# Filler matmuls on the tensor engine around the idle stretches of the GIN kernel: start, end of the first block, layer 0, and the batch-norm waits

A Trainium2 kernel in raw Bass, reviewed for correctness before it was run.

## The reference

~~~python
import numpy as np
import jax
import jax.numpy as jnp
def _softmax(x, axis=-1):
    return jax.nn.softmax(x, axis=axis)
def _gelu(x):
    return jax.nn.gelu(x, approximate=True)
def _silu(x):
    return jax.nn.silu(x)
def _sigmoid(x):
    return jax.nn.sigmoid(x)
def _layernorm(x, axis=-1, eps=1e-05):
    m = jnp.mean(x, axis=axis, keepdims=True)
    v = jnp.var(x, axis=axis, keepdims=True)
    return (x - m) / jnp.sqrt(v + eps)
def _scatter_add(tgt, idx, src, axis=0):
    return tgt.at[idx].add(src)
def _segment_sum(src, seg, n):
    return jax.ops.segment_sum(src, seg, n)
kernel_name = 'mk_gnn_preln_d1_gnn_r32_9c816e'
def setup_inputs(seed: int=0):
    np.random.seed(seed)
    _w = jnp.asarray
    def _rec_inputs():
        import jax
        import jax.numpy as jnp
        _gk = jax.random.key(seed)
        x = -0.0003713 + 1 * jax.random.normal(jax.random.fold_in(_gk, 1), (3125, 128), jnp.float32)
        _s = jax.random.randint(jax.random.fold_in(_gk, 2), (50000,), 0, 3125, jnp.int32)
        _d = jax.random.randint(jax.random.fold_in(_gk, 3), (50000,), 0, 3125, jnp.int32)
        _loop = jnp.arange(3125, dtype=jnp.int32)
        src = jnp.concatenate([_s, _d, _loop])
        dst = jnp.concatenate([_d, _s, _loop])
        _o = jnp.argsort(dst, stable=True)
        src = src[_o]
        dst = dst[_o]
        edge_attr_16 = jax.random.uniform(jax.random.fold_in(_gk, 11), (103125, 16), jnp.float32, 0.0, 1)
        return (x, src, dst, edge_attr_16)
    x, src, dst, edge_attr_16 = _rec_inputs()
    def _L0_gnn_setup():
        import jax, jax.numpy as jnp
        import numpy as np
        N_NODES = 3125
        N_EDGES = 50000
        EMB = 128
        EDGE_F = 16
        BN_EPS = 1e-05
        def _gin_conv(x, src, dst, edge_attr, w1, b1, bn_w, bn_b, w2, b2, ew, eb):
            edge_emb = edge_attr @ ew.T + eb
            n = x.shape[0]
            agg_x = jax.ops.segment_sum(x[src], dst, num_segments=n) + x
            agg_e = jax.ops.segment_sum(edge_emb, dst, num_segments=n) + eb
            h = jnp.concatenate([agg_x, agg_e], axis=1)
            h = h @ w1.T + b1
            mean = jnp.mean(h, axis=0)
            var = jnp.mean((h - mean) ** 2, axis=0)
            h = (h - mean) * jax.lax.rsqrt(var + BN_EPS) * bn_w + bn_b
            h = jax.nn.relu(h)
            return h @ w2.T + b2
        key = jax.random.key(seed)
        ks = jax.random.split(key, 12)
        s = 0.05
        x = jax.random.normal(ks[0], (N_NODES, EMB), jnp.float32)
        edge_attr = jax.random.uniform(ks[1], (N_EDGES, EDGE_F), jnp.float32)
        edge_index = jax.random.randint(ks[2], (2, N_EDGES), 0, N_NODES, jnp.int32)
        W1 = jax.random.normal(ks[3], (5, 2 * EMB, 2 * EMB), jnp.float32) * s
        B1 = jax.random.normal(ks[4], (5, 2 * EMB), jnp.float32) * s
        BNW = jax.random.uniform(ks[5], (5, 2 * EMB), jnp.float32, 0.5, 1.5)
        BNB = jax.random.normal(ks[6], (5, 2 * EMB), jnp.float32) * s
        W2 = jax.random.normal(ks[7], (5, EMB, 2 * EMB), jnp.float32) * s
        B2 = jax.random.normal(ks[8], (5, EMB), jnp.float32) * s
        EW = jax.random.normal(ks[9], (5, EMB, EDGE_F), jnp.float32) * s
        EB = jax.random.normal(ks[10], (5, EMB), jnp.float32) * s
        return {'x': x, 'edge_attr': edge_attr, 'W1': W1, 'B1': B1, 'BNW': BNW, 'BNB': BNB, 'W2': W2, 'B2': B2, 'EW': EW, 'EB': EB, 'edge_index': edge_index}
    _L0_gnn_all = _L0_gnn_setup()
    _L0_gnn_in = {k: v for k, v in _L0_gnn_all.items() if k in ('W1', 'B1', 'BNW', 'BNB', 'W2', 'B2', 'EW', 'EB')}
    del _L0_gnn_all
    return {'x': x, 'src': src, 'dst': dst, 'edge_attr_16': edge_attr_16, 'L0_gnn_W1': _L0_gnn_in['W1'], 'L0_gnn_B1': _L0_gnn_in['B1'], 'L0_gnn_BNW': _L0_gnn_in['BNW'], 'L0_gnn_BNB': _L0_gnn_in['BNB'], 'L0_gnn_W2': _L0_gnn_in['W2'], 'L0_gnn_B2': _L0_gnn_in['B2'], 'L0_gnn_EW': _L0_gnn_in['EW'], 'L0_gnn_EB': _L0_gnn_in['EB']}
def reference(x, src, dst, edge_attr_16, L0_gnn_W1, L0_gnn_B1, L0_gnn_BNW, L0_gnn_BNB, L0_gnn_W2, L0_gnn_B2, L0_gnn_EW, L0_gnn_EB):
    import jax
    import jax.numpy as jnp
    def _L0_gnn_ref(x, edge_attr, W1, B1, BNW, BNB, W2, B2, EW, EB, edge_index):
        import jax, jax.numpy as jnp
        import numpy as np
        N_NODES = 3125
        N_EDGES = 50000
        EMB = 128
        EDGE_F = 16
        BN_EPS = 1e-05
        def _gin_conv(x, src, dst, edge_attr, w1, b1, bn_w, bn_b, w2, b2, ew, eb):
            edge_emb = edge_attr @ ew.T + eb
            n = x.shape[0]
            agg_x = jax.ops.segment_sum(x[src], dst, num_segments=n) + x
            agg_e = jax.ops.segment_sum(edge_emb, dst, num_segments=n) + eb
            h = jnp.concatenate([agg_x, agg_e], axis=1)
            h = h @ w1.T + b1
            mean = jnp.mean(h, axis=0)
            var = jnp.mean((h - mean) ** 2, axis=0)
            h = (h - mean) * jax.lax.rsqrt(var + BN_EPS) * bn_w + bn_b
            h = jax.nn.relu(h)
            return h @ w2.T + b2
        src, dst = (edge_index[0], edge_index[1])
        h = x
        for l in range(5):
            h = _gin_conv(h, src, dst, edge_attr, W1[l], B1[l], BNW[l], BNB[l], W2[l], B2[l], EW[l], EB[l])
            if l < 4:
                h = jax.nn.relu(h)
        return h
    edge_index = jnp.stack([src, dst])
    h = jnp.maximum(_layernorm(x, axis=-1), 0.0)
    x = x + _L0_gnn_ref(h, edge_attr_16, L0_gnn_W1, L0_gnn_B1, L0_gnn_BNW, L0_gnn_BNB, L0_gnn_W2, L0_gnn_B2, L0_gnn_EW, L0_gnn_EB, edge_index)
    return x
_drawn_inputs = setup_inputs
def setup_inputs(seed=0):
    import zlib
    import numpy as np
    out = dict(_drawn_inputs(seed))
    spreads = {}
    factors = {}
    for name, (base, spread) in spreads.items():
        noise = np.random.default_rng([zlib.crc32(name.encode()), seed]).standard_normal(out[name].shape)
        drawn = base * np.exp(spread * noise) if base else spread * noise
        out[name] = jnp.asarray(drawn.astype(out[name].dtype))
    for name, factor in factors.items():
        out[name] = (out[name] * factor).astype(out[name].dtype)
    return out
~~~

## The kernel before

This version passed the check below.

Parts that the change does not touch are left out, as marked.

~~~python
import concourse.bass as bass
from concourse import mybir
from contextlib import ExitStack
P = 128
N_NODES, D = 3125, 128
N_EDGES, EDGE_F = 103125, 16
HID = 2 * D
LAYERS = 5
EPS = 1e-5
NODE_TILES = -(-N_NODES // P)
LAST_ROWS = N_NODES - (NODE_TILES - 1) * P
REC = 1 + EDGE_F
GW = 3
SG = 6
SC = SG * GW
COLS = 25 * 7 * SC
STRIPS = COLS // SC
GROUPS = COLS // GW
CHUNKS = 7
CW = COLS // CHUNKS
CSTRIPS = CW // SC
WIN_G = P
WIN = 2 * P
STEP = 8
AW = NODE_TILES * GW
AP = AW + 1
SLOTS = 2
DST_SLOTS = 2
CNT_BANKS = 3
FIRSTS = -(-N_EDGES // WIN) - 1
LIN = (FIRSTS + 1) * WIN
PAIRS = LIN + WIN
FAR = 1 << 20
STRIPS0, GB = 10, 126
BLOCK0 = STRIPS0 * SG
BLOCKS = 1 + -(-(GROUPS - BLOCK0) // GB)
KEYG = BLOCK0 + (BLOCKS - 1) * GB
CHUNK_GROUPS = GROUPS // CHUNKS
OV = 2
KEYS = KEYG + OV * CHUNKS
ROW_TILES = 33
RUN = 11
TILES = ROW_TILES * NODE_TILES
STEPS = -(-(-(-N_EDGES // P)) // RUN)
DW = 40
LEAD = 6
ATTR_PARTS = [(k, min(k + 2, NODE_TILES)) for k in range(0, NODE_TILES, 2)]
X_PARTS = ((0, 6), (6, 12), (12, 18), (18, 25))
DST_ROWS = (13, 12)
ORDER = -(-N_EDGES // P)
SELF_TILE = TILES
BATCH = 5
PAD_TILES = TILES + NODE_TILES
BATCHES = PAD_TILES // BATCH
UNITS = -(-NODE_TILES // 4)
UW = 4 * P
TERMS = 6
SK = TERMS * REC
PIECES = 2
UPPER = 64
LW = 504
WIDTHS = [min(LW, N_NODES - c * LW) for c in range(CHUNKS)]
LN_SCALE = 1024.0
TOP = 2.0 ** 14
ALU = mybir.AluOpType
ACT = mybir.ActivationFunctionType
F32, BF16, FP16, I32 = mybir.dt.float32, mybir.dt.bfloat16, mybir.dt.float16, mybir.dt.int32
AX = mybir.AxisListType
W1A, W2T, B1, BNW, BNB, B2 = 0, 256, 512, 514, 516, 518
WP_COLS = 646
W1B, EWB = 0, 256
MP_COLS = 256 + SK
PLUS1, S_A, S_B, M_A, M_B, EPSC, ZERO, STACK = 0, 1, 2, 3, 4, 5, 6, 8
C_COLS = STACK + SK
ds = bass.ds
STAGE, DST_AT, TAB_AT, X_AT, ATTR_AT = 616, 1640, 1706, 1772, 2028
SUMS_AT, SQUARES_AT, SHIFT_AT, NORM_AT = 7, 20, 34, 36
PICK_AT, OV_KEYS_AT, CHECK_AT = 32, 45, 74
PAIR = 2
OV_AT = (56, 60, 74, 98, 124, 148, 170)
ATTR_AHEAD, X_EVERY, STARTS_AFTER = 12, 2, 24
SPARE_ROWS, LO_AT = 6, 2250
AGG0_AT, AGG0_SPAN = 68, 106
class Steps:
    def __init__(self, engine, sem, base=0):
        self.engine, self.sem, self.base, self.n = engine, sem, base, 0
    def then(self, ins):
        self.n += 1
        ins.then_inc(self.sem, 1)
        self.engine.wait_ge(self.sem, self.base + self.n)
# ... lines 91 to 119 left out
def last_step(c):
    return max(i for i in range(STEPS) if window_of(i, 0) < (c + 1) * CW)
def step_strip(i):
    return max(i - LEAD, 0)
# ... lines 124 to 128 left out
def gin_program(nc, x, first, dst_lin, pair_lin, order, dst_win, src, dst, attr, consts, wpack, mpack, out, rest_dram, starts, picks):
    assert COLS % CHUNKS == 0 and CW % SC == 0 and CHUNKS % 2 == 1 and UNITS % 2 == 1
    assert SG * AW <= 512 and PAD_TILES % BATCH == 0 and TILES * P >= N_EDGES and STEPS * RUN <= TILES
    with ExitStack() as whole:
        def sem(name):
            return whole.enter_context(nc.semaphore(name))
        def sb(ctx, name, shape, dt):
            return ctx.enter_context(nc.sbuf_tensor(name, shape, dt))
        banks = [whole.enter_context(nc.psum_tensor(f"bank{i}", [P, 512], F32)) for i in range(8)]
        adj_t = sb(whole, "adj", [P, NODE_TILES * COLS], BF16)
        adj = adj_t[:, :].rearrange("p (k c) -> p k c", k=NODE_TILES)
        hp_t = sb(whole, "h_pieces", [P, NODE_TILES * PIECES * D], FP16)
        hp = hp_t[:, :].rearrange("p (k s f) -> p k s f", k=NODE_TILES, s=PIECES)
        h1 = sb(whole, "h1", [P, 2, COLS], F32)
        agg0 = h1[:, 1, :]
# ... lines 144 to 151 left out
        def half_of(s):
            return hp[UPPER * s:UPPER * s + LAST_ROWS, NODE_TILES - 1, 0, :]
        def pieces_of(k):
            return range(PIECES if k < NODE_TILES - 1 else 1)
        def units(view, u):
            return view[:, 4 * u:min(4 * u + 4, NODE_TILES)]
        def rest_view(c, w):
            return h1[:, 0, :].bitcast(BF16)[:, ds(c * (2 * LW), w)]
        l_c = sem("consts_loaded")
        l_wp = sem("weights_loaded")
# ... lines 162 to 166 left out
        def edge_weight_product(pe, bank):
            return nc.tensor.matmul(bank[0:SK, 0:HID], mp[:, EWB:EWB + SK], mp[:, W1B:W1B + HID], start=True, stop=True,
                                    skip_group_check=True)
        def edge_weight_pieces(V, steps, mt, bank):
# ... lines 171 to 176 left out
        with ExitStack() as ctx:
# ... lines 178 to 181 left out
            iota_a = sb(ctx, "iota_a", [P, AP], BF16)
            iota_lo = sb(ctx, "iota_lo", [P, P], BF16)
            diag_a = sb(ctx, "diag_a", [SK, SK], BF16)
            diag_b = sb(ctx, "diag_b", [SK, SK], BF16)
# ... lines 186 to 210 left out
            key_lo = carve(KEYS * 2).rearrange("p (g t) -> p g t", t=2)
            sums = agg0[0:REC, 0:CW]
            at = CW
            dst_oh = agg0[:, at:at + DST_SLOTS * RUN * DW].rearrange("p (b x) -> p b x", b=DST_SLOTS)
            at += DST_SLOTS * RUN * DW
            piece = agg0[0:SK, at:at + CW // 2].bitcast(BF16)
            at += CW // 2
            iota_d = agg0[:, at:at + DW]
            assert at + DW <= 4 * CW and LO_AT >= 5 * CW
            at = LO_AT + PAIR * SG * P // 2
            ov_st = agg0[:, at:at + OV * AW // 2].bitcast(BF16)
# ... lines 222 to 340 left out
            with nc.Block() as block:
                @block.sync
                def _(sp):
# ... lines 344 to 399 left out
                    for c in range(CHUNKS):
# ... lines 401 to 403 left out
                        sp.dma_start(adj[UPPER:UPPER + LAST_ROWS, NODE_TILES - 1, c * CW:(c + 1) * CW],
                                     adj[0:LAST_ROWS, NODE_TILES - 1, c * CW:(c + 1) * CW]).then_inc(s_copy, 16)
                    sp.wait_ge(s_copy, 16 * CHUNKS)
                @block.gpsimd
                def _(pool):
# ... lines 409 to 421 left out
                    nc.gpsimd.iota(iota_d, [[1, DW]], base=0, channel_multiplier=0,
                                   allow_small_or_imprecise_dtypes=True).then_inc(s_iota, 1)
                    pool.wait_ge(s_ident0, 1)
                    nc.gpsimd.affine_select(out=ident[:, :], in_=ident[:, :], compare_op=ALU.not_equal, fill=1.0,
# ... lines 426 to 478 left out
                def _(dve):
                    V = nc.vector
# ... lines 481 to 538 left out
                    def one_hots(n, g, tiles):
                        if n >= SLOTS:
                            dve.wait_ge(s_cnt, last_counted(n - SLOTS) + 1)
                        equal(lo_oh[n % SLOTS][:, 0:tiles * P], iota_lo, key_lo[:, g:g + tiles], P, tiles)
                        equal(a_oh[n % SLOTS][:, 0:tiles * AP], iota_a, key_a[:, g:g + tiles], AP, tiles).then_inc(s_oh, 1)
                    dve.wait_ge(s_first, 16)
# ... lines 545 to 557 left out
                    steps.then(last)
                    dve.wait_ge(s_iota, 1)
                    dst_one_hots(0)
                    dst_one_hots(1)
# ... lines 562 to 571 left out
                    for u in range(STRIPS):
# ... lines 573 to 603 left out
                        if (u - NORM_AT - 6) % 4 == 0 and 0 <= i < UNITS - 1:
                            dve.wait_ge(s_hi, i + 1)
                            V.tensor_tensor(units(hp, i)[:, :, 1, :], units(x_st, i), units(hp, i)[:, :, 0, :],
                                            ALU.subtract).then_inc(hp_done, 1)
                        if u == NORM_AT + 4 * UNITS + 2:
# ... lines 609 to 634 left out
                    edge_weight_pieces(V, steps, mt0, stack_ps)
                @block.tensor
                def _(pe):
                    def transpose_keys(bank, at, st, n):
                        return nc.tensor.matmul(bank[:, at:at + n], st, ident[0:n, 0:n], start=(at == 0), stop=True,
                                                skip_group_check=True)
                    def transposes(b):
                        pe.wait_ge(s_key, 2 * b + 2)
                        if b >= 2:
                            pe.wait_ge(s_kout, 2 * b - 2)
                        bank = agg0_ps[b % 2]
                        if b < BLOCKS:
                            transpose_keys(bank, 0, lo_st(b), in_block(b))
# ... lines 648 to 653 left out
                    def counts(n, batch, first, tiles, own=None):
# ... lines 655 to 659 left out
                        for g in range(tiles):
                            last = nc.tensor.matmul(cnt_ps[n % CNT_BANKS][:, g * AW:(g + 1) * AW], lo[:, g * P:(g + 1) * P],
                                                    a[:, g * AP:g * AP + AW], start=(g == 0), stop=True,
                                                    skip_group_check=True)
                        if own is not None:
                            to = cnt_ps[n % CNT_BANKS][:, 0:SG * AW].rearrange("p (g k m) -> p g k m", g=SG, m=GW)
                            for k in range(own * SC // P, min((own * SC + SC - 1) // P, NODE_TILES - 1) + 1):
                                at = SC + own * SC - k * P
                                last = nc.tensor.matmul(to[:, :, k, :], ident, ident_pad[:, at:at + SC], start=False, stop=True,
                                                        skip_group_check=True)
                        last.then_inc(s_cnt, 1)
                    def attr_step(i):
                        pe.wait_ge(s_doh, i + 1)
                        k = i // 3
                        for m, (a, _) in enumerate(ATTR_PARTS):
                            if i == 3 * a:
                                pe.wait_ge(s_attr[m], 16)
                        for q in range(RUN):
                            t = (i % 3) * RUN + q
                            c0 = window_of(i, q)
                            for c in range(CHUNKS):
                                a, b = max(c0, c * CW), min(c0 + DW, (c + 1) * CW)
                                if a >= b:
                                    continue
                                opens = c not in begun
                                if opens:
                                    begun.add(c)
                                    if c >= 2:
                                        pe.wait_ge(s_sums, c - 1)
                                last = nc.tensor.matmul(att_ps[c % 2][0:REC, a - c * CW:b - c * CW],
                                                        attr_i[:, k, t * REC:(t + 1) * REC],
                                                        dst_oh[:, i % DST_SLOTS, q * DW + a - c0:q * DW + b - c0],
                                                        start=opens, stop=True, skip_group_check=True)
                        last.then_inc(s_step, 1)
                        for c in range(CHUNKS):
                            if i == last_step(c):
                                pe.sem_inc(s_att, 1)
                    begun = set()
                    pe.wait_ge(s_ident, 1)
                    for i in range(LEAD):
                        attr_step(i)
                    transposes(0)
                    for u in range(STRIPS):
                        for c in range(CHUNKS):
                            if u == OV_AT[c]:
                                counts(overflow_at(c), overflow_batch(c), 0, OV)
                        for b in range(1, BLOCKS):
                            if u == keys_strip(b) + 1:
                                transposes(b)
                        if u == OV_KEYS_AT + 1:
                            transposes(BLOCKS)
                        counts(strip_at(u), batch_at(u), u % PAIR * SG, SG, u)
                        if u + LEAD < STEPS:
                            attr_step(u + LEAD)
                        for c in range(CHUNKS):
                            if u == step_strip(last_step(c)) + 2:
                                pe.wait_ge(s_sums, c + 1)
                                if c >= 1:
                                    pe.wait_ge(s_s6, c)
                                stack(CW).then_inc(s_stk, 1)
                            if u == step_strip(last_step(c)) + 4:
                                pe.wait_ge(s_diag_m, 1)
                                pe.wait_ge(s_pc, 2 * c + 1)
                                take_off(diag_a, CW).then_inc(s_stk, 1)
                            if u == step_strip(last_step(c)) + 6:
                                pe.wait_ge(s_pc, 2 * c + 2)
                                take_off(diag_b, CW).then_inc(s_stk, 1)
                        if u == CHECK_AT + 6:
                            pe.wait_ge(s_bad, 1)
                            pe.wait_ge(s_s6, CHUNKS)
                            nc.tensor.matmul(stack_ps[0:1, 0:1], bad[:, 4:5], ones[:, :], start=True, stop=True,
                                             skip_group_check=True).then_inc(s_all, 1)
                        for c, k in agg0_steps(u):
                            if k == 0:
                                pe.wait_ge(s_ov, OV * (c + 1))
                                pe.wait_ge(hp_done, UNITS)
                                if c >= 2:
                                    pe.wait_ge(s_agg0_ev, c - 1)
                            if k == NODE_TILES - 1:
                                pe.wait_ge(s_copy, 16 * (c + 1))
                            last = agg0_products(k, c, agg0_ps[c % 2], k == NODE_TILES - 1)
                            if k == NODE_TILES - 1:
                                last.then_inc(s_agg0, 1)
                    c = CHUNKS - 1
                    pe.wait_ge(l_mp, 16)
                    pe.wait_ge(s_flag, 1)
                    edge_weight_product(pe, stack_ps).then_inc(m_ps, 1)
                    pe.wait_ge(s_ov, OV * CHUNKS)
                    pe.wait_ge(s_agg0_ev, c - 1)
                    for k in range(NODE_TILES):
                        if k == NODE_TILES - 1:
                            pe.wait_ge(s_copy, 16 * CHUNKS)
                        last = agg0_products(k, c, agg0_ps[c % 2], k == NODE_TILES - 1)
                    last.then_inc(s_agg0, 1)
                @block.scalar
                def _(act):
                    def keys_out(b):
                        act.wait_ge(s_tr, b + 1)
                        for n, out in enumerate((key_lo, key_a)):
                            if b < BLOCKS:
                                src_ps = agg0_ps[b % 2][:, n * GB:n * GB + in_block(b)]
                                nc.scalar.activation(out[:, base_of(b):base_of(b) + in_block(b)],
                                                     src_ps.unsqueeze(2).to_broadcast([P, in_block(b), 2]),
                                                     ACT.Copy).then_inc(s_kout, 1)
                            else:
                                src_ps = agg0_ps[b % 2][:, n * GB:n * GB + OV * CHUNKS].rearrange("p (i c) -> p c i", i=OV)
                                nc.scalar.activation(out[:, KEYG:KEYG + OV * CHUNKS].rearrange("p (c i) t -> p c i t", i=OV),
                                                     src_ps.unsqueeze(3).to_broadcast([P, CHUNKS, OV, 2]),
                                                     ACT.Copy).then_inc(s_kout, 1)
                    def normalise(k):
                        nc.scalar.activation(x_st[:, k, :], x_st[:, k, :], ACT.Relu, bias=ln_shift[:, k:k + 1],
                                             scale=ln_rstd[:, k:k + 1]).then_inc(s_y, 1)
                    def high_piece(i):
                        act.wait_ge(s_y, min(4 * i + 4, NODE_TILES))
                        nc.scalar.activation(units(hp, i)[:, :, 0, :], units(x_st, i), ACT.Copy).then_inc(s_hi, 1)
                    def chunk_out(c):
                        act.wait_ge(s_agg0, c + 1)
                        if c == 5:
                            act.wait_ge(s_cnt, strip_at(STRIPS - 1) + 1)
                        nc.scalar.activation(agg0[:, c * CW:(c + 1) * CW], agg0_ps[c % 2][:, 0:CW],
                                             ACT.Copy).then_inc(s_agg0_ev, 1)
                    keys_out(0)
                    for u in range(STRIPS):
# ... lines 783 to 798 left out
                        for c in range(CHUNKS):
                            at = u - step_strip(last_step(c))
                            if at == 1:
                                act.wait_ge(s_att, c + 1)
                                if c >= 1:
                                    act.wait_ge(s_stk, 3 * c - 2)
                                nc.scalar.activation(sums, att_ps[c % 2][0:REC, 0:CW], ACT.Copy).then_inc(s_sums, 1)
                            if at == 3:
                                if c == 0:
                                    act.wait_ge(l_c, 16)
                                act.wait_ge(s_stk, 3 * c + 1)
                                stacked_out(piece, CW).then_inc(s_pc, 1)
                            if at == 5:
                                act.wait_ge(s_stk, 3 * c + 2)
                                stacked_out(piece, CW).then_inc(s_pc, 1)
                            if at == 7:
                                act.wait_ge(s_stk, 3 * c + 3)
                                stacked_out(s6[:, c * CW:(c + 1) * CW], CW).then_inc(s_s6, 1)
                        for k in ln_tiles(u, SUMS_AT):
                            for j, (a, _) in enumerate(X_PARTS):
# ... lines 819 to 879 left out
            GCHAIN = 3
            with nc.If(general > 0):
                with nc.Block() as block:
                    @block.sync
                    def _(sp):
# ... lines 885 to 900 left out
                        sp.wait_ge(s_gcopy, 16)
                        sp.dma_start(adj[UPPER:UPPER + LAST_ROWS, NODE_TILES - 1, :],
                                     adj[0:LAST_ROWS, NODE_TILES - 1, :]).then_inc(s_gcopy, 16)
                        sp.wait_ge(s_gcopy, 32)
                        with sp.Fori(0, CHUNKS) as c:
                            with sp.Fori(0, NODE_TILES) as k:
                                sp.wait_ge(s_gfree, c * NODE_TILES + k + 1)
                                sp.dma_start(rest_view(0, CW), rest_dram[:, ds(k * COLS + c * CW, CW)]).then_inc(s_gload, 16)
                    @block.gpsimd
                    def _(pool):
# ... lines 911 to 915 left out
                    def _(dve):
                        V = nc.vector
                        dve.wait_ge(s_gset, 1)
                        with dve.Fori(0, STRIPS) as u:
                            with dve.Fori(0, BATCHES) as t:
# ... lines 921 to 932 left out
                                steps.then(last)
                                equal(g_lo, iota_lo, g_klo, P, BATCH)
                                equal(g_a, iota_a, g_ka.rearrange("p g j t -> p (g j) t"), AP, SG * BATCH)
                                V.tensor_tensor(g_dst.rearrange("p (j w) -> p j w", j=BATCH),
# ... lines 937 to 949 left out
                            dve.wait_ge(s_gst, (u + 1) * 16)
                    @block.tensor
                    def _(pe):
                        def batch(u, t, first_batch):
                            pe.wait_ge(s_goh, u * BATCHES + t + 1)
                            for g in range(SG):
                                for j in range(BATCH):
                                    n = g * BATCH + j
                                    nc.tensor.matmul(cnt_ps[0][:, g * AW:(g + 1) * AW], g_lo[:, j * P:(j + 1) * P],
                                                     g_a[:, n * AP:n * AP + AW], start=(first_batch and n == 0),
                                                     stop=(j == BATCH - 1), skip_group_check=True)
                            for j in range(BATCH):
                                last = nc.tensor.matmul(att_ps[0][0:REC, 0:SC], g_attr[:, j * REC:(j + 1) * REC],
                                                        g_dst[:, j * SC:(j + 1) * SC], start=(first_batch and j == 0),
                                                        stop=(j == BATCH - 1), skip_group_check=True)
# ... lines 965 to 979 left out
                        with pe.Fori(0, CHUNKS) as c:
                            for k in range(NODE_TILES):
                                agg0_products(k, c, agg0_ps[0], False)
                            for k in range(NODE_TILES):
                                pe.wait_ge(s_gload, (c * NODE_TILES + k + 1) * 16)
                                for s in pieces_of(k):
                                    last = nc.tensor.matmul(agg0_ps[0][:, 0:CW], hp[:, k, s, :], rest_view(0, CW), start=False,
                                                            stop=(k == NODE_TILES - 1))
                                last.then_inc(s_gfree, 1)
                            pe.wait_ge(s_gfree, (c + 1) * NODE_TILES + 1)
                            nc.tensor.sem_inc(s_gagg, 1)
                            pe.wait_ge(s_gagg_ev, c + 1)
                    @block.scalar
                    def _(act):
                        with act.Fori(0, STRIPS) as u:
                            act.wait_ge(s_gcnt, (u + 1) * BATCHES)
                            nc.scalar.activation(out_view(u), bank_view(0), ACT.Copy)
                            nc.scalar.activation(sums[:, 0:SC], att_ps[0][0:REC, 0:SC], ACT.Copy).then_inc(s_gev, 1)
                            act.wait_ge(s_gstack, 3 * u + 1)
                            stacked_out(piece[:, 0:SC], SC).then_inc(s_gpc, 1)
# ... lines 1000 to 1003 left out
                        with act.Fori(0, CHUNKS) as c:
                            act.wait_ge(s_gagg, c + 1)
                            nc.scalar.activation(agg0[:, ds(c * CW, CW)], agg0_ps[0][:, 0:CW], ACT.Copy).then_inc(s_gagg_ev, 1)
        with ExitStack() as ctx:
            aggT = sb(ctx, "aggT", [P, LW], F32)
            uw = sb(ctx, "bound_parts", [P, HID], F32)
            mt = uw[0:SK, :]
# ... lines 1011 to 1018 left out
            x_res = hp_t[:, 0:2 * NODE_TILES * D].bitcast(F32).rearrange("p (k f) -> p k f", k=NODE_TILES)
            agg_ps, w2_ps = banks[0:2], banks[2:4]
            w1_ps = [banks[4:6], banks[6:8]]
            l_x = sem("residual_loaded")
# ... lines 1023 to 1046 left out
            BN_STEPS = 4
            WSTEPS, M_STEPS = 16, 4
# ... lines 1049 to 1060 left out
            def hp_view(u, piece):
                k, r = tiles_of(u), rows_of(u)
                return hp[0:r, u * 4:u * 4 + k, piece, :]
            def sums_of(c):
                return aggT[:, 0:WIDTHS[c]] if c < CHUNKS - 1 else row[:, 0, 0:WIDTHS[c]]
            def later(l):
                return not (isinstance(l, int) and l == 0)
            with nc.Block() as block:
                @block.sync
                def _(sp):
                    def load_layer(l):
                        sp.wait_ge(hp_done, (l + 1) * UNITS)
                        sp.dma_start(mp, mpack[ds(l, 1)].rearrange("a p c -> (a p) c")).then_inc(l_mp, 16)
                        sp.dma_start(wp[:, :], wpack[ds(l, 1)].rearrange("a p c -> (a p) c")).then_inc(l_wp, 16)
                        with sp.If(general > 0):
                            for c, w in enumerate(WIDTHS):
                                with sp.Fori(0, NODE_TILES) as k:
                                    sp.wait_ge(rest_free, ((l - 1) * CHUNKS + c) * NODE_TILES + k + 1)
                                    sp.dma_start(rest_view(c, w), rest_dram[:, ds(k * COLS + c * LW, w)]
                                                 ).then_inc(rest_loaded, 16)
                    with sp.Fori(1, LAYERS) as l:
                        load_layer(l)
                    sp.wait_ge(agg_done, (LAYERS - 1) * CHUNKS)
                    sp.dma_start(x_res, x.rearrange("p (k f) -> p k f", k=NODE_TILES)).then_inc(l_x, 16)
                    for u in range(UNITS):
                        sp.wait_ge(o_done, u + 1)
                        if u < UNITS - 1:
                            sp.dma_start(out[u * UW:(u + 1) * UW, :].rearrange("(k p) f -> p k f", p=P),
                                         unit_view(1, u)).then_inc(o_st, 16)
                        else:
                            sp.dma_start(out[u * UW:N_NODES, :], aggT[0:LAST_ROWS, D:2 * D]).then_inc(o_st, 16)
                    sp.wait_ge(o_st, 16 * UNITS)
                @block.tensor
                def _(pe):
                    def aggregate(l, c, b):
                        n, w = (l - 1) * CHUNKS + c, WIDTHS[c]
                        if c >= 2:
                            pe.wait_ge(agg_ev, n - 1)
                        def products(k, stop):
                            for s in pieces_of(k):
                                last = nc.tensor.matmul(agg_ps[b][:, 0:w], hp[:, k, s, :], adj[:, k, c * LW:c * LW + w],
                                                        start=(k == 0 and s == 0), stop=stop and s == pieces_of(k)[-1])
                            return last
                        for k in range(NODE_TILES - 1):
                            if c == 0 and k % 4 == 0:
                                pe.wait_ge(hp_done, l * UNITS + k // 4 + 1)
                            products(k, False)
                        if c == 0:
                            pe.wait_ge(hp_done, (l + 1) * UNITS)
                        with pe.If(general > 0):
                            for k in range(NODE_TILES):
                                pe.wait_ge(rest_loaded, (n * NODE_TILES + k + 1) * 16)
                                for s in pieces_of(k):
                                    last = nc.tensor.matmul(agg_ps[b][:, 0:w], hp[:, k, s, :], rest_view(c, w),
                                                            start=False, stop=False)
                                last.then_inc(rest_free, 1)
                            products(NODE_TILES - 1, True).then_inc(agg_done, 1)
                        with pe.Else():
                            products(NODE_TILES - 1, True).then_inc(agg_done, 1)
                    def hidden(l, c, b):
                        w = WIDTHS[c]
                        if c == 0:
# ... lines 1123 to 1126 left out
                        for h in range(2):
                            nc.tensor.matmul(w1_ps[b][h][:, 0:w], m6[:, h * P:(h + 1) * P], s6[:, c * LW:c * LW + w],
                                             start=True, stop=False)
                        if later(l):
                            pe.wait_ge(agg_ev, (l - 1) * CHUNKS + c + 1)
                        sums_in = sums_of(c) if later(l) else agg0[:, c * LW:c * LW + w]
                        for h in range(2):
                            nc.tensor.matmul(w1_ps[b][h][:, 0:w], wp[:, W1A + h * P:W1A + (h + 1) * P], sums_in,
                                             start=False, stop=True).then_inc(w1_done, 1)
                    def edge_weights(l):
                        pe.wait_ge(l_mp, (l + 1) * 16)
                        edge_weight_product(pe, w2_ps[0]).then_inc(m_ps, 1)
                    def bounds(l):
                        pe.wait_ge(uw_done, l + 1)
                        for h in range(2):
                            last = nc.tensor.matmul(w2_ps[1][:, 0:D], ones[:, :], uw[:, h * P:(h + 1) * P],
                                                    start=(h == 0), stop=(h == 1))
                        last.then_inc(bound, 1)
                    def project(l, u, final):
                        if u == 0 and not final:
                            pe.wait_ge(w2_scaled, l + 1)
                        pe.wait_ge(relu_done, l * UNITS + u + 1)
                        if u == 0:
                            pe.wait_ge(relu0_done, l + 1)
                        if u >= 2:
                            pe.wait_ge(t_done, l * UNITS + u - 1)
                        r = rows_of(u)
                        for j in range(tiles_of(u)):
                            for h in range(2):
                                a = u * UW + j * P
                                last = nc.tensor.matmul(w2_ps[u % 2][0:r, j * P:(j + 1) * P], h1[:, h, a:a + r],
                                                        wp[:, W2T + h * P:W2T + (h + 1) * P], start=(h == 0), stop=(h == 1))
                        last.then_inc(w2_done, 1)
                    def layer(l, final):
                        aggregate(l, 0, 0)
                        edge_weights(l)
                        aggregate(l, 1, 1)
                        hidden(l, 0, 0)
                        aggregate(l, 2, 0)
                        hidden(l, 1, 1)
                        if not final:
                            bounds(l)
                        for c in range(3, CHUNKS):
                            aggregate(l, c, c % 2)
                            hidden(l, c - 1, (c - 1) % 2)
                        hidden(l, CHUNKS - 1, 0)
                        for u in range(UNITS):
                            project(l, u, final)
                    pe.wait_ge(ones_done, 1)
                    pe.sem_inc(rest_free, 1)
                    for c in range(CHUNKS):
                        hidden(0, c, c % 2)
                        if c == 1:
                            bounds(0)
                    for u in range(UNITS):
                        project(0, u, False)
                    for l in range(1, LAYERS - 1):
                        layer(l, False)
                    layer(LAYERS - 1, True)
                @block.scalar
                def _(act):
                    def evac_agg(l, c, b, final):
                        n = (l - 1) * CHUNKS + c
                        act.wait_ge(agg_done, n + 1)
                        if 1 <= c < CHUNKS - 1:
                            act.wait_ge(w1_done, (l * CHUNKS + c) * 2)
                        if c == CHUNKS - 1 and not final:
                            act.wait_ge(w2_scaled, l + 1)
                        nc.scalar.activation(sums_of(c), agg_ps[b][:, 0:WIDTHS[c]], ACT.Copy).then_inc(agg_ev, 1)
                    def evac_h1(l, c, b):
                        for h in range(2):
                            if c == CHUNKS - 1 and h == 1:
                                act.wait_ge(st_last, l + 1)
                            else:
                                act.wait_ge(st_done, l * (2 * CHUNKS - 1) + 2 * c + h + 1)
                            last = nc.scalar.activation(h1[:, h, c * LW:c * LW + WIDTHS[c]], w1_ps[b][h][:, 0:WIDTHS[c]], ACT.Identity,
                                                        bias=wp[:, B1 + h:B1 + h + 1])
                        last.then_inc(h1_ev, 1)
                    def relu(l, u):
                        for h in range(1 if u == 0 else 2):
                            v = h1[:, h, u * UW:min((u + 1) * UW, N_NODES)]
                            last = nc.scalar.activation(v, v, ACT.Relu, bias=shift[:, h:h + 1], scale=scale[:, h:h + 1])
# ... lines 1209 to 1237 left out
                def _(dve):
                    V = nc.vector
# ... lines 1240 to 1342 left out
def kernel(x, src, dst, edge_attr_16, L0_gnn_W1, L0_gnn_B1, L0_gnn_BNW, L0_gnn_BNB, L0_gnn_W2, L0_gnn_B2,
# ... lines 1344 to 1402 left out
    ins = [nc.dram_tensor(n, a.shape, mybir.dt.from_np(a.dtype), kind="ExternalInput").ap() for n, a in arrays.items()]
    out = nc.dram_tensor("out", (N_NODES, D), F32, kind="ExternalOutput").ap()
    def scratch(name, shape, dt):
        return nc.dram_tensor(name, shape, dt, kind="Internal").ap()
# ... lines 1407 to 1411 left out
~~~

## The change

The change keeps the PE array busy where it would otherwise wait, so that its clock stays at the full rate for the real matmuls that follow. It issues dummy matmuls at four points: before the first attribute step, after the last layer-0 aggregation chunk, at the start of the layer block, and between the last `hidden` and the first `project` of each layer. Each dummy reads operands already in SBUF and writes a PSUM bank that is free at that point. Nobody reads the dummy results, so the outputs should stay the same.

~~~diff
--- before.py
+++ after.py
@@ -59,8 +59,9 @@
 PIECES = 2
 UPPER = 64
 LW = 504
 WIDTHS = [min(LW, N_NODES - c * LW) for c in range(CHUNKS)]
+WARM_START, WARM_TAIL, WARM_FLAG, WARM_NORM = 45, 4, 4, 15
 LN_SCALE = 1024.0
 TOP = 2.0 ** 14
 ALU = mybir.AluOpType
 ACT = mybir.ActivationFunctionType
@@ -695,8 +696,11 @@
                             if i == last_step(c):
                                 pe.sem_inc(s_att, 1)
                     begun = set()
                     pe.wait_ge(s_ident, 1)
+                    pe.wait_ge(s_iota, 1)
+                    for n in range(WARM_START):
+                        nc.tensor.matmul(agg0_ps[1][:, 0:P], iota_lo[:, :], iota_lo[:, :], start=True, stop=True)
                     for i in range(LEAD):
                         attr_step(i)
                     transposes(0)
                     for u in range(STRIPS):
@@ -750,8 +754,10 @@
                         if k == NODE_TILES - 1:
                             pe.wait_ge(s_copy, 16 * CHUNKS)
                         last = agg0_products(k, c, agg0_ps[c % 2], k == NODE_TILES - 1)
                     last.then_inc(s_agg0, 1)
+                    for n in range(WARM_TAIL):
+                        nc.tensor.matmul(att_ps[1][:, 0:CW], hp[:, 0, 0, :], adj[:, 0, 0:CW], start=True, stop=True)
                 @block.scalar
                 def _(act):
                     def keys_out(b):
                         act.wait_ge(s_tr, b + 1)
@@ -1091,8 +1097,11 @@
                             sp.dma_start(out[u * UW:N_NODES, :], aggT[0:LAST_ROWS, D:2 * D]).then_inc(o_st, 16)
                     sp.wait_ge(o_st, 16 * UNITS)
                 @block.tensor
                 def _(pe):
+                    def keep_busy(n):
+                        for _ in range(n):
+                            nc.tensor.matmul(agg_ps[1][:, 0:LW], hp[:, 0, 0, :], adj[:, 0, 0:LW], start=True, stop=True)
                     def aggregate(l, c, b):
                         n, w = (l - 1) * CHUNKS + c, WIDTHS[c]
                         if c >= 2:
                             pe.wait_ge(agg_ev, n - 1)
@@ -1169,16 +1178,19 @@
                         for c in range(3, CHUNKS):
                             aggregate(l, c, c % 2)
                             hidden(l, c - 1, (c - 1) % 2)
                         hidden(l, CHUNKS - 1, 0)
+                        keep_busy(WARM_NORM)
                         for u in range(UNITS):
                             project(l, u, final)
                     pe.wait_ge(ones_done, 1)
                     pe.sem_inc(rest_free, 1)
+                    keep_busy(WARM_FLAG)
                     for c in range(CHUNKS):
                         hidden(0, c, c % 2)
                         if c == 1:
                             bounds(0)
+                    keep_busy(WARM_NORM)
                     for u in range(UNITS):
                         project(0, u, False)
                     for l in range(1, LAYERS - 1):
                         layer(l, False)
~~~

## The check

The check is the build for the chip, then a run in the instruction-level simulator with its race detector on. The run must end, and the outputs must be finite and agree with the reference within bounds. The ways it can end:

A. it passes
B. a data race: two accesses to the same memory (SBUF, PSUM or DRAM) that nothing orders, a PSUM bank conflict among them
C. a semaphore race: a wait that different increments can meet, or an increment or clear that is not ordered with a wait and can change what the wait sees
D. deadlock or hang: instructions wait on each other for ever, whether the build finds the cycle, the simulator stops, or the run times out
E. NaN or inf turns up in an output or on the way
F. wrong values: finite, but they differ from the reference by more than the check allows
G. a read of memory that was never written or still holds another tile's data, or an access out of bounds
H. the build refuses the kernel: no space, an operand or instruction that the hardware rules do not allow, or a check of the builder such as low-precision accumulation
I. the chip stops the program with an error

## The review, before the run

The motive is sound. The Trainium skill, "TensorE: Matmul & The Clock Gate", says the array falls back to half rate after an idle window of about 3.4 µs. For each filler, the questions are who owns the bank written and who may be writing the operands.

**WARM_START.**
- The bank is `agg0_ps[1]`. Its first real use shown is `transposes(1)`, later on the same engine, and that opens with `start=(at == 0)`. Safe.
- The operand `iota_lo` is guarded by `pe.wait_ge(s_iota, 1)`. The visible increment sits on the `iota_d` instruction. This holds only if `iota_lo` is produced earlier on Pool, in the part left out. It is a moderate doubt.

**WARM_TAIL.**
- The bank is `att_ps[1]`, and `CW` = 3150/7 = 450 columns, under 512.
- Its last reader is the `sums` copy for chunk 5. PE has passed `pe.wait_ge(s_sums, c + 1)` for every chunk by then.
- `hp` and `adj` are covered by `pe.wait_ge(hp_done, UNITS)` and the `s_ov` waits, and the chunk-6 products have just read `hp`. Safe, given the block boundary.

**WARM_FLAG.**
- It writes `agg_ps[1]` before any aggregate of this block.
- `hp` is next written only after layer 0's `w2_done`. That increment comes from a later PE matmul, so PE order covers the read. Safe.

**WARM_NORM, bank.**
- Chunk 5 uses `agg_ps[1]`. `hidden(l, 5, …)` waits for `agg_ev` to reach `(l-1)*7 + 6`, so ACT has evacuated the bank before the filler overwrites it.
- The next layer's chunk 1 restarts the bank with `start=True`.
- Every filler is a complete start/stop group of at most 504 columns, so no accumulation stays open.

**WARM_NORM, operand, layers 0 to 3.** The fillers read `hp[:, 0, 0, :]`. The new `hp` for the next layer comes out of `project`, issued after the fillers on PE. Safe.

**WARM_NORM, operand, last layer.** This place deserves the least trust. `layer(LAYERS - 1, True)` runs `keep_busy(WARM_NORM)` as well, since the call has no `if not final`. In that layer the memory under `hp` changes owner:

`x_res = hp_t[:, 0:2 * NODE_TILES * D].bitcast(F32)` covers 2·25·128 = 6400 fp16 columns, the whole of `hp_t`. SP refills it with:

`sp.wait_ge(agg_done, (LAYERS - 1) * CHUNKS)`
`sp.dma_start(x_res, x.rearrange(...)).then_inc(l_x, 16)`

The threshold is 4·7 = 28. `aggregate(4, 6, 0)` has n = 27 and supplies the 28th `agg_done`. Before the change that was the last read of `hp`, so the guard was exact.

Now PE goes on through `hidden(4, 5)` and `hidden(4, 6)` and then issues 15 matmuls that read `hp[:, 0, 0, :]`. That is the first 256 bytes of each partition, or `x_res[:, 0, 0:64]`.
- Nothing makes SP wait for these reads.
- Nothing makes PE wait on `l_x` before them. `hidden(4, 6)` waits on `agg_ev`, not on `l_x`.
- The DMA write and the PE reads are therefore unordered.

They also plausibly overlap in time. The load is 1.6 MB, several µs including about 2 µs fixed cost. The fillers start a few µs after the 28th `agg_done` and last about 3 µs.

The filler result in `agg_ps[1]` is discarded, so the output would probably still be right. The race detector judges the accesses, though, not the use of the result. If the DMA lands first, fp32 bits read as fp16 can include NaN or inf.

**Other points.** Mixing fp16 `hp` with bf16 `adj` already occurs in `aggregate`. The fillers increment no semaphore, so all counts stay as they were. No new wait can form a cycle, because `s_iota` comes from Pool independently of PE. Shapes stay in bounds.

Skipping the fillers when `final`, or having them read something other than `hp` there, would restore the order.

Chances: A 10, B 78, C 2, D 1, E 3, F 1, G 3, H 2, I 0.

Forecast: B

## The result

The version failed with a data race.

~~~text
RaceCondition: Single-core race (core 0)
READ(h_pieces) without proper synchronization with prior op WRITE(h_pieces) that updates residual_loaded to 16, but this READ only waited on residual_loaded >= 0. The prior op is SDMA packets on HWDGE queue of SP (qSPDynamicHW) engines 0,1,2,3,4,5,6,7,8,9,10,11,12,13,14,15 (#53 on engine 0).
Prior Instruction I-5904 :  SP DMACopy wait:S[agg_done]>=28 out=[dt.float32@h_pieces_set:[[3200, 128], [1, 3200]]] in=[dt.float32@x_set:[[3200, 128], [1, 3200]]] queue=qSPDynamicHW mode=Copy oob_is_err=True cce_op=AluOpType.bypass single_packet=False ant_dge_precooked=True  update:S[residual_loaded]+=16
Current Instruction I-10099 :  PE Matmult out=[dt.float32@bank1_set:[[512, 128], [1, 504]]] in=[dt.bfloat16@adj_set:[[78750, 128], [1, 504]], dt.float16@h_pieces_set:[[6400, 128], [1, 128]]] start_tensor_calc=True stop_tensor_calc=True tile_size=(128, 128) tile_position=(0, 0) 
~~~

## The repair

A later version passed the same check. Against the failing version:

~~~diff
--- before.py
+++ after.py
@@ -750,19 +750,19 @@
                     edge_weight_product(pe, stack_ps).then_inc(m_ps, 1)
                     pe.wait_ge(s_ov, OV * CHUNKS)
                     pe.wait_ge(s_agg0_ev, c - 1)
                     for k in range(NODE_TILES):
                         if k == NODE_TILES - 1:
                             pe.wait_ge(s_copy, 16 * CHUNKS)
                         last = agg0_products(k, c, agg0_ps[c % 2], k == NODE_TILES - 1)
                     last.then_inc(s_agg0, 1)
                     for n in range(WARM_TAIL):
-                        nc.tensor.matmul(att_ps[1][:, 0:CW], hp[:, 0, 0, :], adj[:, 0, 0:CW], start=True, stop=True)
+                        nc.tensor.matmul(att_ps[1][:, 0:CW], adj[:, 0, 0:P], adj[:, 0, 0:CW], start=True, stop=True)
                 @block.scalar
                 def _(act):
                     def keys_out(b):
                         act.wait_ge(s_tr, b + 1)
                         for n, out in enumerate((key_lo, key_a)):
                             if b < BLOCKS:
                                 src_ps = agg0_ps[b % 2][:, n * GB:n * GB + in_block(b)]
                                 nc.scalar.activation(out[:, base_of(b):base_of(b) + in_block(b)],
                                                      src_ps.unsqueeze(2).to_broadcast([P, in_block(b), 2]),
@@ -1094,19 +1094,19 @@
                             sp.dma_start(out[u * UW:(u + 1) * UW, :].rearrange("(k p) f -> p k f", p=P),
                                          unit_view(1, u)).then_inc(o_st, 16)
                         else:
                             sp.dma_start(out[u * UW:N_NODES, :], aggT[0:LAST_ROWS, D:2 * D]).then_inc(o_st, 16)
                     sp.wait_ge(o_st, 16 * UNITS)
                 @block.tensor
                 def _(pe):
                     def keep_busy(n):
                         for _ in range(n):
-                            nc.tensor.matmul(agg_ps[1][:, 0:LW], hp[:, 0, 0, :], adj[:, 0, 0:LW], start=True, stop=True)
+                            nc.tensor.matmul(agg_ps[1][:, 0:LW], adj[:, 0, 0:P], adj[:, 0, 0:LW], start=True, stop=True)
                     def aggregate(l, c, b):
                         n, w = (l - 1) * CHUNKS + c, WIDTHS[c]
                         if c >= 2:
                             pe.wait_ge(agg_ev, n - 1)
                         def products(k, stop):
                             for s in pieces_of(k):
                                 last = nc.tensor.matmul(agg_ps[b][:, 0:w], hp[:, k, s, :], adj[:, k, c * LW:c * LW + w],
                                                         start=(k == 0 and s == 0), stop=stop and s == pieces_of(k)[-1])
                             return last
~~~

## Which parts matter

Each of these was run through the same check:

- only the part of the repair at lines 759 to 759 (from `nc.tensor.matmul(att_ps[1][:, 0:CW], hp[:, 0, 0, :], adj[:, 0, 0:CW], `) of the failing version: failed with a data race, as before
- only the part of the repair at lines 1103 to 1103 (from `nc.tensor.matmul(agg_ps[1][:, 0:LW], hp[:, 0, 0, :], adj[:, 0, 0:LW], `) of the failing version: passed the check

## Why

**The fault.** `keep_busy` makes every filler it issues read `hp[:, 0, 0, :]`, and `layer` calls it in each of the layers 1 to 4, the last one included:

`hidden(l, CHUNKS - 1, 0)`
`keep_busy(WARM_NORM)`

In the last layer the memory of `hp` gets a second owner. `x_res` is `hp_t[:, 0:2 * NODE_TILES * D].bitcast(F32)`, which is 2·25·128 = 6400 fp16 columns, or 3200 fp32. That is the whole row, and it matches the `[1, 3200]` float32 output of the DMACopy in the message. SP starts that load directly after this wait:

`sp.wait_ge(agg_done, (LAYERS - 1) * CHUNKS)`

**The count.** The threshold is 4·7 = 28. Each `aggregate` adds one to `agg_done`, layers 1 to 4 have seven each, and `aggregate(4, 6, 0)` adds the 28th. In the old program no later PE instruction shown read `hp`, so this wait held the load until the last reader had finished. In the new program PE goes on to `hidden(4, 5, 1)` and `hidden(4, 6, 0)`, then issues 15 fillers that read `hp`.

SP does not wait for those fillers, since they come after the 28th `agg_done`. PE does not wait for the load either. The message says so: the read "only waited on residual_loaded >= 0".

**Which matmul it is.** The message shows `bank1_set` with 504 columns, and `start_tensor_calc=True stop_tensor_calc=True`. `agg_ps` is `banks[0:2]`, so bank 1 is `agg_ps[1]`, and 504 is `LW`. A product of `aggregate` cannot carry both flags, because `start` needs k = 0 and `stop` comes only at k = 24. So the matmul is a `keep_busy` filler.

Only the last layer's fillers follow the 28th increment in PE order. All earlier calls precede it on the same engine and are covered by the existing wait. Which of the 15 was reported is not settled.

**The repair.** The line that matters is the one in `keep_busy`: its stationary operand becomes `adj[:, 0, 0:P]`. Both operands are then `adj`, which is not the target of the residual load. The conflicting read is gone, so this is a cure and not a silencing; the run with only that line passed.

The matching edit in the `WARM_TAIL` loop has nothing to do with the failure. With that edit alone the race stayed. That loop belongs to the earlier block, where `hp` still holds layer 0's pieces and PE has already waited for `hp_done`.

Leaving out the last layer's `keep_busy(WARM_NORM)`, for instance with `if not final`, would by the same reasoning also remove the read. Making SP wait for an increment carried by the last filler would leave the read in place but order the load after it. Neither was run.

**Not settled.** How far the load and the fillers overlap in time is not shown. Nor is there a measurement of what the fillers gain in clock rate.

## On a chip

On a chip the DMA and the PE reads would be unordered in the same way, so a filler could read half-replaced bytes. By the code shown, its product goes to `agg_ps[1]` after that bank's last reader, and a read does not disturb `x_res`, so no wrong output is expected; lines left out could not be checked. This rests on the code alone, and no chip run is shown.

## The review in hindsight

The review forecast B and named the exact pair of accesses. The deciding step was to treat the operand of `WARM_NORM` separately for the last layer. There it noticed that `x_res` aliases all of `hp_t` and counted `agg_done` to 28. It then asked which PE instructions come after that increment.

It also kept the discarded result apart from the unordered access, and so did not conclude that an unread product makes the read harmless to the check. One of its two suggested fixes, reading something other than `hp`, is what the repair does, in every layer.

Its moderate doubt about `iota_lo` and `s_iota` was not borne out: the repair leaves those lines alone and the later version passed. No real flaw affects the forecast.

## What to carry to other kernels

An added read extends the life of its operand, even when its result is thrown away. Look for every view that reuses the operand's memory, and for the semaphore count that releases it, then check that the new read is ordered before the increment that reaches that count. When a filler sits in a function shared by all layers, check the last layer separately, because buffers can be handed over there. For a dummy instruction, prefer an operand that is already written and that nothing rewrites later, and check the bank it writes as well.
